# A change to a kernel

A Trainium2 kernel in Tile for eight cores. Each change is traced through the code before it is run; then its result is given, and at the end why.

## The inputs

From the reference program:

~~~python
kernel_name = 'mk_prb_d1_jaxref_r8_6be1d0'
_drawn_inputs = setup_float32
def setup_float32(seed: int=0):
    np.random.seed(seed)
    _w = jnp.asarray
    def _L0_attn_setup():
        import jax, jax.numpy as jnp
        import numpy as np
        import math
        HIDDEN = 128
        HEADS = 16
        HEAD_DIM = HIDDEN // HEADS
        B, S = (2, 256)
        def _xavier(key, shape):
            fan_in, fan_out = (shape[1], shape[0])
            limit = math.sqrt(6.0 / (fan_in + fan_out))
            return jax.random.uniform(key, shape, jnp.float32, -limit, limit)
        key = jax.random.key(0)
        ks = jax.random.split(key, 5)
        x = jax.random.normal(ks[0], (B, S, HIDDEN), jnp.float32)
        Wq = _xavier(ks[1], (HIDDEN, HIDDEN))
        Wk = _xavier(ks[2], (HIDDEN, HIDDEN))
        Wv = _xavier(ks[3], (HIDDEN, HIDDEN))
        Wo = _xavier(ks[4], (HIDDEN, HIDDEN))
        bq = jnp.zeros((HIDDEN,), jnp.float32)
        bk = jnp.zeros((HIDDEN,), jnp.float32)
        bv = jnp.zeros((HIDDEN,), jnp.float32)
        bo = jnp.zeros((HIDDEN,), jnp.float32)
        return {'x': x, 'Wq': Wq, 'bq': bq, 'Wk': Wk, 'bk': bk, 'Wv': Wv, 'bv': bv, 'Wo': Wo, 'bo': bo}
    _L0_attn_in = _L0_attn_setup()
    def _L0_ffn_setup():
        import jax, jax.numpy as jnp
        import numpy as np
        key = jax.random.key(0)
        k1, k2, k3 = jax.random.split(key, 3)
        B, T, D, E = (4, 256, 128, 8)
        x = jax.random.normal(k1, (B, T, D), dtype=jnp.float32)
        gate_w = jax.random.normal(k2, (E, D), dtype=jnp.float32) * (1.0 / np.sqrt(D))
        bound = float(np.sqrt(6.0 / (D + D)))
        We = jax.random.uniform(k3, (E, D, D), dtype=jnp.float32, minval=-bound, maxval=bound)
        return {'x': x, 'gate_w': gate_w, 'We': We}
    _L0_ffn_in = _L0_ffn_setup()
    _d = {'L0_attn_x': _L0_attn_in['x'], 'L0_attn_Wq': _L0_attn_in['Wq'], 'L0_attn_bq': _L0_attn_in['bq'], 'L0_attn_Wk': _L0_attn_in['Wk'], 'L0_attn_bk': _L0_attn_in['bk'], 'L0_attn_Wv': _L0_attn_in['Wv'], 'L0_attn_bv': _L0_attn_in['bv'], 'L0_attn_Wo': _L0_attn_in['Wo'], 'L0_attn_bo': _L0_attn_in['bo'], 'L0_ffn_gate_w': _L0_ffn_in['gate_w'], 'L0_ffn_We': _L0_ffn_in['We']}
    _x0 = _d['L0_attn_x']
    _d['L0_attn_x'] = jax.random.normal(jax.random.fold_in(jax.random.key(0), 1), (32, 256, 128), dtype=_x0.dtype)
    del _x0
    return _d
def setup_float32(seed=0):
    import zlib
    import numpy as np
    out = dict(_drawn_inputs(seed))
    spreads = {'L0_attn_bq': (0.0, 0.582),
     'L0_attn_bk': (0.0, 0.8),
     'L0_attn_bv': (0.0, 0.1),
     'L0_attn_bo': (0.0, 0.1)}
    factors = {}
    for name, (base, spread) in spreads.items():
        noise = np.random.default_rng([zlib.crc32(name.encode()), seed]).standard_normal(out[name].shape)
        drawn = base * np.exp(spread * noise) if base else spread * noise
        out[name] = jnp.asarray(drawn.astype(out[name].dtype))
    for name, factor in factors.items():
        out[name] = (out[name] * factor).astype(out[name].dtype)
    return out
def setup_inputs():
    return {k: jnp.asarray(v).astype(jnp.bfloat16) for k, v in setup_float32(0).items()}
~~~

## The kernel

This version passes the check below.

~~~python
import numpy as np
import ml_dtypes
from concourse import mybir
import concourse.bass as bass
from concourse.libnrt import (
    PhysicalAddress,
    get_dma_mask_from_physical,
    logical_to_physical_core_id,
)
BF = mybir.dt.bfloat16
F32 = mybir.dt.float32
AF = mybir.ActivationFunctionType
OP = mybir.AluOpType
AX = mybir.AxisListType
NEG = -1e30
def input_shard_spec():
    return {"L0_attn_x": (("core_a", "core_b", "hbm"), None, None)}
def bc(ap, axis, n):
    ap = ap.unsqueeze(axis)
    shape = list(ap.shape)
    shape[axis] = n
    return ap.to_broadcast(shape)
def constants():
    p = np.arange(128)
    ident = np.eye(128)
    r = p % 32
    col = np.arange(128)
    maskl = (r[:, None] == (col % 32)[None, :]).astype(np.float64)
    nat = 2 * (r % 16) + r // 16
    maskr = np.where(nat[:, None] > nat[None, 0:32], NEG, 0.0)
    kmask = ((p[:, None] % 32) // 8 == np.arange(128)[None, :] // 32).astype(np.float64)
    vmask = (p[:, None] // 32 == np.arange(4)[None, :]).astype(np.float64)
    selbo = np.zeros((128, 128))
    selbo[9, :] = 1.0
    ones = np.ones((128, 128))
    parts = dict(ident=ident, maskl=maskl, maskr=maskr, kmask=kmask,
                 vmask=vmask, selbo=selbo, ones=ones)
    off, o = {}, 0
    for k, v in parts.items():
        off[k] = (o, o + v.shape[1])
        o += v.shape[1]
    blob = np.concatenate(list(parts.values()), axis=1).astype(ml_dtypes.bfloat16)
    return blob, off
CHUNKS = [[0, 4], [1, 3], [2, 5, 6, 7]]
PIECES = {0: [(0, 128)], 1: [(32, 32), (64, 64)], 2: [(64, 64)], 3: [(96, 32)]}
def kernel(tc, ins, outs):
    nc = tc.nc
    x = ins["L0_attn_x"]
    out = outs[0]
    blob, off = constants()
    blob_d = nc.inline_tensor(blob.view(np.uint8), name="cblob").bitcast(BF)
    NB = blob.shape[1]
    scale = float(1.0 / np.sqrt(8.0))
    nc.scalar.preload_act_table_set("natural_log_exp_and_others")
    wscr = nc.dram_tensor("wscr", [64, 128], BF)
    with tc.sbuf_pool(name="sb", bufs=1) as sb, tc.sbuf_pool(name="eb", bufs=4) as eb, \
            tc.psum_pool(name="ps", bufs=1) as ps:
        def T(shape, dt, name):
            return sb.tile(shape, dt, name=name)
        xt = T([128, 4, 2, 128], BF, "xt")
        cb = T([128, NB], BF, "cb")
        rows = T([10, 128], BF, "rows")
        w4 = T([128, 4, 128], BF, "w4")
        we = T([128, 8, 128], BF, "we")
        C = {k: cb[:, a:b] for k, (a, b) in off.items()}
        rowsA = T([2, 128], BF, "rowsA")
        def xload(b0, b1):
            nc.sync.dma_start(out=xt[:, b0:b1].rearrange("p b t d -> p b (t d)"),
                              in_=x[b0:b1].rearrange("b (p t) d -> p b (t d)", t=2))
        def wload(i, n):
            nc.sync.dma_start(out=w4[:, i], in_=ins["L0_attn_" + n][:, :])
        xload(0, 1)
        nc.sync.dma_start(out=cb[:], in_=blob_d[:, :])
        wload(0, "Wq")
        wload(1, "Wk")
        for i, n in enumerate(["bq", "bk"]):
            nc.sync.dma_start(out=rowsA[i:i + 1, :], in_=ins["L0_attn_" + n][:].unsqueeze(0))
        xload(1, 4)
        nc.gpsimd.dma_start(out=rows[0:8, :], in_=ins["L0_ffn_gate_w"][:, :])
        for i, n in enumerate(["bv", "bo"]):
            nc.gpsimd.dma_start(out=rows[8 + i:9 + i, :], in_=ins["L0_attn_" + n][:].unsqueeze(0))
        wload(2, "Wv")
        wload(3, "Wo")
        nc.sync.dma_start(out=we[:], in_=ins["L0_ffn_We"][:, :, :].rearrange("e d m -> d e m"))
        SA = ps.tile([128, 3, 512], F32, name="SA")
        SB = ps.tile([128, 2, 512], F32, name="SB")
        AV = ps.tile([128, 2, 4, 4, 9], F32, name="AV")
        MI = ps.tile([128, 512], F32, name="MI")
        FV = ps.tile([128, 512], F32, name="FV")
        MIb = MI[:].bitcast(BF).rearrange("p (a b) -> p a b", b=128)
        FVb = FV[:].bitcast(BF).rearrange("p (a b) -> p a b", b=128)
        SBb = SB[:].rearrange("p a b -> p (a b)").bitcast(BF).rearrange("p (a b) -> p a b", b=128)
        stats = T([128, 8, 6], F32, "stats")
        mv = T([128, 8, 2], F32, "mv")
        lnv = T([128, 8], F32, "lnv")
        rstd = T([128, 8], F32, "rstd")
        epsc = T([128, 1], F32, "epsc")
        nc.vector.memset(epsc[:], 1e-5)
        xn = T([128, 8, 128], BF, "xn")
        xT = T([128, 8, 128], BF, "xT")
        xnT = T([128, 4, 8, 2, 16], BF, "xnT")
        wT = T([128, 4, 128], BF, "wT")
        gT = T([128, 8], BF, "gT")
        bT = T([128, 4], F32, "bT")
        bqs = T([128, 1], F32, "bqs")
        bvb = T([128, 128], BF, "bvb")
        QT = T([128, 4, 256], BF, "QT")
        KT = T([128, 4, 8, 32], BF, "KT")
        Kz = T([128, 4, 8, 128], BF, "Kz")
        Vc = T([128, 4, 32, 9], BF, "Vc")
        Vx = T([128, 4, 32, 4, 9], BF, "Vx")
        vm = T([128, 4], F32, "vm")
        at = T([128, 4, 2, 128], BF, "at")
        attnT = T([128, 4, 256], BF, "attnT")
        rec = T([128, 4, 2, 16], F32, "rec")
        xc = T([128, 4, 256], F32, "xc")
        cbc = T([128, 128], F32, "cbc")
        wbt = T([128, 8, 8, 128], BF, "wbt")
        xs = T([128, 8, 8, 128], BF, "xs")
        yo = T([128, 4, 256], BF, "yo")
        recv = T([128, 8, 4, 256], BF, "recv")
        mm = nc.tensor.matmul
        def ln(b):
            for t in range(2):
                i = 2 * b + t
                nc.vector.bn_stats(stats[:, i], xt[:, b, t])
                nc.vector.bn_aggr(mv[:, i], stats[:, i])
            s = slice(2 * b, 2 * b + 2)
            nc.scalar.activation(lnv[:, s], mv[:, s, 1], AF.Ln, bias=epsc[:], scale=1.0)
            nc.scalar.activation(rstd[:, s], lnv[:, s], AF.Exp, scale=-0.5)
            for t in range(2):
                i = 2 * b + t
                nc.vector.tensor_scalar(xn[:, i], xt[:, b, t], mv[:, i, 0:1], rstd[:, i:i + 1],
                                        OP.subtract, OP.mult)
        def xTrans(b):
            for t in range(2):
                nc.tensor.transpose(FVb[:, t], xt[:, b, t], C["ident"])
            nc.scalar.activation(xT[:, 2 * b:2 * b + 2], FVb[:, 0:2], AF.Copy)
        def xnTrans(b):
            for t in range(2):
                nc.tensor.transpose(MIb[:, t], xn[:, 2 * b + t], C["ident"])
            nc.vector.tensor_copy(xnT[:, b].rearrange("d k t p -> d t k p"),
                                  MIb[:, 0:2].rearrange("d t (k p) -> d t k p", p=16))
        def wqk():
            for i in range(2):
                nc.tensor.transpose(SBb[:, i], w4[:, i], C["ident"])
            nc.scalar.activation(wT[:, 0:2], SBb[:, 0:2], AF.Copy)
            nc.tensor.transpose(SBb[:, 8, 0:2], rowsA[:], C["ident"][0:2, 0:2])
            nc.vector.tensor_copy(bT[:, 0:2], SBb[:, 8, 0:2])
            nc.vector.tensor_scalar(bqs[:], bT[:, 0:1], scale, None, OP.mult)
        def wvo():
            for i in range(2, 4):
                nc.tensor.transpose(SBb[:, i], w4[:, i], C["ident"])
            nc.scalar.activation(wT[:, 2:4], SBb[:, 2:4], AF.Copy)
            nc.gpsimd.memset(Vc[:, :, :, 8:9], 1.0)
            nc.vector.tensor_copy(vm[:], C["vmask"])
        def wgate():
            nc.tensor.transpose(FVb[:, 7, 0:10], rows[:], C["ident"][0:10, 0:10])
            nc.vector.tensor_copy(gT[:], FVb[:, 7, 0:8])
            nc.vector.tensor_copy(bT[:, 2:4], FVb[:, 7, 8:10])
        def qk(b):
            r = xnT[:, b].rearrange("d k t p -> d (k t p)")
            mm(MI[:, 0:256], lhsT=wT[:, 0], rhs=r, start=True, stop=True)
            mm(MI[:, 256:512], lhsT=wT[:, 1], rhs=r, start=True, stop=True)
            nc.vector.tensor_scalar(KT[:, b].rearrange("d k p -> d (k p)"), MI[:, 256:512],
                                    bT[:, 1:2], None, OP.add)
            nc.scalar.activation(QT[:, b], MI[:, 0:256], AF.Identity, bias=bqs[:], scale=scale)
            nc.vector.tensor_tensor(Kz[:, b].rearrange("p k (j c) -> p k j c", j=4), bc(KT[:, b], 2, 4),
                                    bc(C["kmask"].rearrange("p (j c) -> p j c", j=4), 1, 8), OP.mult)
        def vproj(b):
            wv = wT[:, 2].rearrange("d (s j e) -> d j s e", s=4, j=4)
            for kb in range(8):
                l = xnT[:, b, kb].rearrange("d t p -> d (t p)")
                for j in range(4):
                    mm(MI[32 * j:32 * j + 32, 32 * kb:32 * kb + 32], lhsT=l, rhs=wv[:, j],
                       start=(kb == 0), stop=(kb == 7), skip_group_check=True)
            nc.vector.tensor_copy(Vc[:, b, :, 0:8], MI[:, 0:256].rearrange("p (a e) -> p a e", e=8))
            for j in range(4):
                nc.gpsimd.tensor_scalar(Vx[:, b, :, j], Vc[:, b], vm[:, j:j + 1], 1.0, OP.mult, OP.mult)
        def gates():
            for i in range(8):
                mm(FV[:, 128 + 8 * i:136 + 8 * i], lhsT=xT[:, i], rhs=gT[:], start=(i == 0), stop=(i == 7),
                   skip_group_check=True)
            mm(FV[:, 192:200], lhsT=C["ones"], rhs=gT[:], start=False, stop=True, skip_group_check=True)
            z0 = T([128, 8, 8], F32, "z0")
            G = T([128, 8], F32, "G")
            nc.vector.tensor_copy(z0[:], FV[:, 128:192])
            nc.vector.tensor_copy(G[:], FV[:, 192:200])
            mg = T([128, 8, 8], F32, "mg")
            v1 = T([128, 8], F32, "v1")
            v2 = T([128, 8], F32, "v2")
            eq = T([128, 8, 8], F32, "eq")
            z2 = T([128, 8, 8], F32, "z2")
            sel = T([128, 8, 8], F32, "sel")
            ez = T([128, 8, 8], F32, "ez")
            sm = T([128, 8], F32, "sm")
            rs = T([128, 8], F32, "rs")
            wb = T([128, 8, 8], BF, "wb")
            V = nc.vector
            V.tensor_tensor(mg[:], bc(mv[:, :, 0], 2, 8), bc(G[:], 1, 8), OP.mult)
            V.tensor_tensor(z0[:], z0[:], mg[:], OP.subtract)
            V.tensor_reduce(v1[:], z0[:], AX.X, OP.max)
            V.tensor_tensor(z0[:], z0[:], bc(v1[:], 2, 8), OP.subtract)
            V.tensor_scalar(eq[:], z0[:], 0.0, -3e38, OP.is_ge, OP.mult)
            V.tensor_tensor(z2[:], z0[:], eq[:], OP.add)
            V.tensor_reduce(v2[:], z2[:], AX.X, OP.max)
            V.tensor_tensor(sel[:], z0[:], bc(v2[:], 2, 8), OP.is_ge)
            V.tensor_tensor(z0[:], z0[:], bc(rstd[:], 2, 8), OP.mult)
            nc.scalar.activation(ez[:], z0[:], AF.Exp)
            V.tensor_tensor(ez[:], ez[:], sel[:], OP.mult)
            V.tensor_reduce(sm[:], ez[:], AX.X, OP.add)
            V.reciprocal(rs[:], sm[:])
            V.tensor_tensor(wb[:], ez[:], bc(rs[:], 2, 8), OP.mult)
            nc.tensor.transpose(FVb[0:64, 6], wb[:].rearrange("p a e -> p (a e)"), C["ident"])
            wts = T([64, 128], BF, "wts")
            V.tensor_copy(wts[:], FVb[0:64, 6])
            nc.sync.dma_start(out=wscr[:, :], in_=wts[:])
            for h in range(4):
                nc.sync.dma_start(
                    out=wbt[:, 2 * h:2 * h + 2].rearrange("p a e q -> p (a e q)"),
                    in_=wscr[16 * h:16 * h + 16, :].rearrange("a q -> (a q)").partition_broadcast(128))
        def xscale(b):
            for i in (2 * b, 2 * b + 1):
                eng = nc.vector if i % 4 != 3 else nc.gpsimd
                eng.tensor_tensor(xs[:, i].rearrange("d e (k p) -> d e k p", p=16),
                                        bc(xnT[:, i // 2, :, i % 2], 1, 8),
                                        wbt[:, i].rearrange("d e (k p) -> d e k p", p=16), OP.mult)
        def resid():
            nc.vector.tensor_copy(bvb[:], bT[:, 2:3].to_broadcast([128, 128]))
            mm(FV[:, 256:384], lhsT=bvb[:], rhs=wT[:, 3], start=True, stop=False)
            mm(FV[:, 256:384], lhsT=C["selbo"][0:10, :], rhs=rows[:], start=False, stop=True)
            nc.vector.tensor_copy(cbc[:], FV[:, 256:384])
            for b in range(4):
                nc.gpsimd.tensor_tensor(xc[:, b].rearrange("p (t d) -> p t d", t=2), xt[:, b],
                                        bc(cbc[:], 1, 2), OP.add)
        def fill(g, chunks):
            st = (SA, SB)[g % 2]
            m = len(chunks)
            os_ = [0] * m
            depth = max(len(CHUNKS[c]) for (_, c, _) in chunks)
            for n in range(depth):
                for i, (b, c, s) in enumerate(chunks):
                    if n >= len(CHUNKS[c]):
                        continue
                    kb = CHUNKS[c][n]
                    W = 256 - 32 * kb
                    R = slice(32 * s, 32 * s + 32)
                    mm(st[:, i, os_[i]:os_[i] + W], lhsT=Kz[R, b, kb], rhs=QT[R, b, 32 * kb:256],
                       start=(n == 0), stop=False, skip_group_check=True)
                for i, (b, c, s) in enumerate(chunks):
                    if n >= len(CHUNKS[c]):
                        continue
                    R = slice(32 * s, 32 * s + 32)
                    mm(st[:, i, os_[i]:os_[i] + 32], lhsT=C["maskl"][R, :], rhs=C["maskr"][R, :],
                       start=False, stop=True, skip_group_check=True)
                    os_[i] += 256 - 32 * CHUNKS[c][n]
            e = eb.tile([128, 3, 384], BF, name="e")
            nc.scalar.activation(e[:, 0:m], st[:, 0:m, 0:384], AF.Exp)
            return e
        def av(chunk, ei):
            b, c, s = chunk
            o = 0
            for kb in CHUNKS[c]:
                for qb in range(kb, 8):
                    p0 = 32 * (qb % 4)
                    q = o + 32 * (qb - kb)
                    mm(AV[p0:p0 + 32, qb // 4, s], lhsT=ei[:, q:q + 32], rhs=Vx[:, b, 4 * kb + s],
                       start=(s == 0 and kb == 0 and qb < 4), stop=False, skip_group_check=True)
                o += 256 - 32 * kb
        def norm(b):
            a = AV[:].rearrange("p t s j e -> p t (s j) e")
            nc.vector.reciprocal(rec[:, b], a[:, :, :, 8])
            for t in range(2):
                nc.vector.tensor_tensor(at[:, b, t].rearrange("p (h e) -> p h e", e=8), a[:, t, :, 0:8],
                                        bc(rec[:, b, t], 2, 8), OP.mult)
        def attnt(b):
            for t in range(2):
                nc.tensor.transpose(MIb[:, t], at[:, b, t], C["ident"])
            nc.vector.tensor_copy(attnT[:, b].rearrange("d (t k p) -> d k t p", t=2, p=16),
                                  MIb[:, 0:2].rearrange("d a (k t p) -> d (a k) t p", t=2, p=16))
        def ffn(b):
            for t in range(2):
                i = 2 * b + t
                o = FV[:, 256 + 128 * t:384 + 128 * t]
                for e in range(8):
                    mm(o, lhsT=xs[:, i, e], rhs=we[:, e], start=(t == 0 and e == 0), stop=False,
                       skip_group_check=True)
        def wo(b):
            for t in range(2):
                o = FV[:, 256 + 128 * t:384 + 128 * t]
                mm(o, lhsT=attnT[:, b, 128 * t:128 * t + 128], rhs=wT[:, 3],
                   start=False, stop=True, skip_group_check=True)
            nc.vector.tensor_tensor(yo[:, b], FV[:, 256:512], xc[:, b], OP.add)
        with tc.collective(replica_groups=[list(range(8))], shared_outs=[recv[:]], sems=4) as cc:
            ln(0)
            wqk()
            xnTrans(0)
            qk(0)
            wvo()
            vproj(0)
            xTrans(0)
            for b in range(1, 4):
                ln(b)
                xTrans(b)
            stream = [(b, c, s) for b in range(4) for c in range(3) for s in range(4)]
            fills, i = [], 0
            while i < 48:
                m = 3 if len(fills) % 2 == 0 else 2
                fills.append(stream[i:i + m])
                i += m
            pend = []
            left = [12] * 4
            def drain(pend):
                for ch, ei in pend:
                    av(ch, ei)
                    b = ch[0]
                    left[b] -= 1
                    if left[b] == 0:
                        norm(b)
                        ffn(b)
                        attnt(b)
                        wo(b)
            for g, ch in enumerate(fills):
                e = fill(g, ch)
                if any(c[1:] == (0, 0) for c in ch):
                    b = ch[0][0]
                    b = [c[0] for c in ch if c[1:] == (0, 0)][0]
                    if b < 3:
                        xnTrans(b + 1)
                        qk(b + 1)
                        vproj(b + 1)
                drain(pend)
                pend = [(c, e[:, i]) for i, c in enumerate(ch)]
                if g == 0:
                    wgate()
                    gates()
                    resid()
                if g in (4, 8, 12, 16):
                    xscale(g // 4 - 1)
            drain(pend)
            ov = out[:, :, :].rearrange("(r b) (p t) d -> p r b (t d)", b=4, t=2)
            for arm in tc.SwitchCoreId([mybir.EngineType.Pool, mybir.EngineType.SP], n=256):
                rank = arm.logical % 8
                me = logical_to_physical_core_id(arm.logical, arm.node_id_4)
                base = arm.logical - rank
                root = logical_to_physical_core_id(base, arm.node_id_4)
                pa = PhysicalAddress.from_phys(root, node_id=arm.node_id_4)
                if rank == 0:
                    masks = [get_dma_mask_from_physical(
                        logical_to_physical_core_id(base + r, arm.node_id_4), root) for r in range(1, 8)]
                    total = sum(bin(m).count("1") for m in masks)
                    cc.wait_entry_barrier(synchronizes=[recv[:]])
                    for b in range(4):
                        nc.sync.dma_start(out=ov[:, 0, b], in_=yo[:, b])
                        cc.wait_inc(cc.sems[b], total, acquire=[recv[:, 1:8, b]])
                        nc.sync.dma_start(out=ov[:, 1:8, b], in_=recv[:, 1:8, b])
                else:
                    mask = get_dma_mask_from_physical(me, root)
                    for b in range(4):
                        cc.remote_dma(recv[:, rank, b], yo[:, b], remote_sem=cc.sems[b], pid=pa.pnc,
                                      routing_id=pa.rid, dma_engine_mask=mask)
~~~

## The check

Each version is built for the chip and then run in the instruction-level simulator with its race detector on. The run must end, and the outputs must be finite and agree with the reference within bounds. A version can fail by a data race, a semaphore race, a deadlock, NaN or inf, wrong values, a read of memory that it has not written, or a refusal by the build. The simulator fills memory that was never written with NaN and refuses most reads of bytes that still belong to an earlier tile. Tile gives a tile its slot at its first write; tiles of one tag take their slots in the order in which the code first writes them, while other ready work may be reordered; a deadlock over slots is found when the kernel is built.

## Change 1, to the kernel above

~~~diff
--- before.py
+++ after.py
@@ -31,7 +31,7 @@
     kmask = ((p[:, None] % 32) // 8 == np.arange(128)[None, :] // 32).astype(np.float64)
     vmask = (p[:, None] // 32 == np.arange(4)[None, :]).astype(np.float64)
     selbo = np.zeros((128, 128))
-    selbo[9, :] = 1.0
+    selbo[8, :] = 1.0
     ones = np.ones((128, 128))
     parts = dict(ident=ident, maskl=maskl, maskr=maskr, kmask=kmask,
                  vmask=vmask, selbo=selbo, ones=ones)
@@ -53,35 +53,35 @@
     scale = float(1.0 / np.sqrt(8.0))
     nc.scalar.preload_act_table_set("natural_log_exp_and_others")
     wscr = nc.dram_tensor("wscr", [64, 128], BF)
-    with tc.sbuf_pool(name="sb", bufs=1) as sb, tc.sbuf_pool(name="eb", bufs=4) as eb, \
+    with tc.sbuf_pool(name="sb", bufs=1) as sb, tc.sbuf_pool(name="eb", bufs=6) as eb, \
             tc.psum_pool(name="ps", bufs=1) as ps:
         def T(shape, dt, name):
             return sb.tile(shape, dt, name=name)
         xt = T([128, 4, 2, 128], BF, "xt")
         cb = T([128, NB], BF, "cb")
-        rows = T([10, 128], BF, "rows")
+        rows = T([9, 128], BF, "rows")
         w4 = T([128, 4, 128], BF, "w4")
         we = T([128, 8, 128], BF, "we")
         C = {k: cb[:, a:b] for k, (a, b) in off.items()}
-        rowsA = T([2, 128], BF, "rowsA")
+        bcol = T([128, 4], BF, "bcol")
         def xload(b0, b1):
             nc.sync.dma_start(out=xt[:, b0:b1].rearrange("p b t d -> p b (t d)"),
                               in_=x[b0:b1].rearrange("b (p t) d -> p b (t d)", t=2))
         def wload(i, n):
             nc.sync.dma_start(out=w4[:, i], in_=ins["L0_attn_" + n][:, :])
+        for i, n in enumerate(["bq", "bk"]):
+            nc.gpsimd.dma_start(out=bcol[:, i:i + 1], in_=ins["L0_attn_" + n][:].unsqueeze(1))
         xload(0, 1)
         nc.sync.dma_start(out=cb[:], in_=blob_d[:, :])
+        wload(1, "Wk")
         wload(0, "Wq")
-        wload(1, "Wk")
-        for i, n in enumerate(["bq", "bk"]):
-            nc.sync.dma_start(out=rowsA[i:i + 1, :], in_=ins["L0_attn_" + n][:].unsqueeze(0))
         xload(1, 4)
-        nc.gpsimd.dma_start(out=rows[0:8, :], in_=ins["L0_ffn_gate_w"][:, :])
-        for i, n in enumerate(["bv", "bo"]):
-            nc.gpsimd.dma_start(out=rows[8 + i:9 + i, :], in_=ins["L0_attn_" + n][:].unsqueeze(0))
         wload(2, "Wv")
+        nc.sync.dma_start(out=rows[0:8, :], in_=ins["L0_ffn_gate_w"][:, :])
         wload(3, "Wo")
         nc.sync.dma_start(out=we[:], in_=ins["L0_ffn_We"][:, :, :].rearrange("e d m -> d e m"))
+        nc.gpsimd.dma_start(out=bcol[:, 2:3], in_=ins["L0_attn_bv"][:].unsqueeze(1))
+        nc.gpsimd.dma_start(out=rows[8:9, :], in_=ins["L0_attn_bo"][:].unsqueeze(0))
         SA = ps.tile([128, 3, 512], F32, name="SA")
         SB = ps.tile([128, 2, 512], F32, name="SB")
         AV = ps.tile([128, 2, 4, 4, 9], F32, name="AV")
@@ -95,7 +95,6 @@
         lnv = T([128, 8], F32, "lnv")
         rstd = T([128, 8], F32, "rstd")
         epsc = T([128, 1], F32, "epsc")
-        nc.vector.memset(epsc[:], 1e-5)
         xn = T([128, 8, 128], BF, "xn")
         xT = T([128, 8, 128], BF, "xT")
         xnT = T([128, 4, 8, 2, 16], BF, "xnT")
@@ -120,53 +119,52 @@
         yo = T([128, 4, 256], BF, "yo")
         recv = T([128, 8, 4, 256], BF, "recv")
         mm = nc.tensor.matmul
-        def ln(b):
-            for t in range(2):
-                i = 2 * b + t
-                nc.vector.bn_stats(stats[:, i], xt[:, b, t])
-                nc.vector.bn_aggr(mv[:, i], stats[:, i])
-            s = slice(2 * b, 2 * b + 2)
+        def ln_stats(b):
+            for t in range(2):
+                nc.vector.bn_stats(stats[:, 2 * b + t], xt[:, b, t])
+            for t in range(2):
+                nc.vector.bn_aggr(mv[:, 2 * b + t], stats[:, 2 * b + t])
+        def ln_rstd(b0, b1):
+            s = slice(2 * b0, 2 * b1)
             nc.scalar.activation(lnv[:, s], mv[:, s, 1], AF.Ln, bias=epsc[:], scale=1.0)
             nc.scalar.activation(rstd[:, s], lnv[:, s], AF.Exp, scale=-0.5)
-            for t in range(2):
-                i = 2 * b + t
-                nc.vector.tensor_scalar(xn[:, i], xt[:, b, t], mv[:, i, 0:1], rstd[:, i:i + 1],
+        def ln_xn(b):
+            for i in (2 * b, 2 * b + 1):
+                nc.vector.tensor_scalar(xn[:, i], xt[:, b, i % 2], mv[:, i, 0:1], rstd[:, i:i + 1],
                                         OP.subtract, OP.mult)
-        def xTrans(b):
-            for t in range(2):
-                nc.tensor.transpose(FVb[:, t], xt[:, b, t], C["ident"])
-            nc.scalar.activation(xT[:, 2 * b:2 * b + 2], FVb[:, 0:2], AF.Copy)
+        def xTrans(b0, b1):
+            n = 2 * (b1 - b0)
+            for i in range(n):
+                nc.tensor.transpose(FVb[:, i], xt[:, b0 + i // 2, i % 2], C["ident"])
+            nc.scalar.activation(xT[:, 2 * b0:2 * b1], FVb[:, 0:n], AF.Copy)
         def xnTrans(b):
             for t in range(2):
                 nc.tensor.transpose(MIb[:, t], xn[:, 2 * b + t], C["ident"])
             nc.vector.tensor_copy(xnT[:, b].rearrange("d k t p -> d t k p"),
                                   MIb[:, 0:2].rearrange("d t (k p) -> d t k p", p=16))
-        def wqk():
-            for i in range(2):
-                nc.tensor.transpose(SBb[:, i], w4[:, i], C["ident"])
-            nc.scalar.activation(wT[:, 0:2], SBb[:, 0:2], AF.Copy)
-            nc.tensor.transpose(SBb[:, 8, 0:2], rowsA[:], C["ident"][0:2, 0:2])
-            nc.vector.tensor_copy(bT[:, 0:2], SBb[:, 8, 0:2])
+        def wtr(i, j):
+            for k in range(i, j):
+                nc.tensor.transpose(SBb[:, k], w4[:, k], C["ident"])
+        def wev(i, j):
+            nc.scalar.activation(wT[:, i:j], SBb[:, i:j], AF.Copy)
+        def bias():
+            nc.vector.tensor_copy(bT[:, 0:2], bcol[:, 0:2])
             nc.vector.tensor_scalar(bqs[:], bT[:, 0:1], scale, None, OP.mult)
-        def wvo():
-            for i in range(2, 4):
-                nc.tensor.transpose(SBb[:, i], w4[:, i], C["ident"])
-            nc.scalar.activation(wT[:, 2:4], SBb[:, 2:4], AF.Copy)
-            nc.gpsimd.memset(Vc[:, :, :, 8:9], 1.0)
-            nc.vector.tensor_copy(vm[:], C["vmask"])
         def wgate():
-            nc.tensor.transpose(FVb[:, 7, 0:10], rows[:], C["ident"][0:10, 0:10])
+            nc.tensor.transpose(FVb[:, 7, 0:8], rows[0:8, :], C["ident"][0:8, 0:8])
             nc.vector.tensor_copy(gT[:], FVb[:, 7, 0:8])
-            nc.vector.tensor_copy(bT[:, 2:4], FVb[:, 7, 8:10])
-        def qk(b):
+        def qk(b, split=False):
             r = xnT[:, b].rearrange("d k t p -> d (k t p)")
+            mm(MI[:, 256:512], lhsT=wT[:, 1], rhs=r, start=True, stop=True)
             mm(MI[:, 0:256], lhsT=wT[:, 0], rhs=r, start=True, stop=True)
-            mm(MI[:, 256:512], lhsT=wT[:, 1], rhs=r, start=True, stop=True)
             nc.vector.tensor_scalar(KT[:, b].rearrange("d k p -> d (k p)"), MI[:, 256:512],
                                     bT[:, 1:2], None, OP.add)
             nc.scalar.activation(QT[:, b], MI[:, 0:256], AF.Identity, bias=bqs[:], scale=scale)
-            nc.vector.tensor_tensor(Kz[:, b].rearrange("p k (j c) -> p k j c", j=4), bc(KT[:, b], 2, 4),
-                                    bc(C["kmask"].rearrange("p (j c) -> p j c", j=4), 1, 8), OP.mult)
+            kz = Kz[:, b].rearrange("p k (j c) -> p k j c", j=4)
+            km = C["kmask"].rearrange("p (j c) -> p j c", j=4)
+            for ks in ([slice(0, 8, 4), slice(1, 4), slice(5, 8)] if split else [slice(0, 8)]):
+                n = len(range(8)[ks])
+                nc.vector.tensor_tensor(kz[:, ks], bc(KT[:, b, ks], 2, 4), bc(km, 1, n), OP.mult)
         def vproj(b):
             wv = wT[:, 2].rearrange("d (s j e) -> d j s e", s=4, j=4)
             for kb in range(8):
@@ -177,14 +175,14 @@
             nc.vector.tensor_copy(Vc[:, b, :, 0:8], MI[:, 0:256].rearrange("p (a e) -> p a e", e=8))
             for j in range(4):
                 nc.gpsimd.tensor_scalar(Vx[:, b, :, j], Vc[:, b], vm[:, j:j + 1], 1.0, OP.mult, OP.mult)
-        def gates():
+        def gates_mm():
             for i in range(8):
                 mm(FV[:, 128 + 8 * i:136 + 8 * i], lhsT=xT[:, i], rhs=gT[:], start=(i == 0), stop=(i == 7),
                    skip_group_check=True)
             mm(FV[:, 192:200], lhsT=C["ones"], rhs=gT[:], start=False, stop=True, skip_group_check=True)
+        def gates():
             z0 = T([128, 8, 8], F32, "z0")
             G = T([128, 8], F32, "G")
-            nc.vector.tensor_copy(z0[:], FV[:, 128:192])
             nc.vector.tensor_copy(G[:], FV[:, 192:200])
             mg = T([128, 8, 8], F32, "mg")
             v1 = T([128, 8], F32, "v1")
@@ -198,7 +196,7 @@
             wb = T([128, 8, 8], BF, "wb")
             V = nc.vector
             V.tensor_tensor(mg[:], bc(mv[:, :, 0], 2, 8), bc(G[:], 1, 8), OP.mult)
-            V.tensor_tensor(z0[:], z0[:], mg[:], OP.subtract)
+            V.tensor_tensor(z0[:], FV[:, 128:192].rearrange("p (a e) -> p a e", e=8), mg[:], OP.subtract)
             V.tensor_reduce(v1[:], z0[:], AX.X, OP.max)
             V.tensor_tensor(z0[:], z0[:], bc(v1[:], 2, 8), OP.subtract)
             V.tensor_scalar(eq[:], z0[:], 0.0, -3e38, OP.is_ge, OP.mult)
@@ -211,6 +209,11 @@
             V.tensor_reduce(sm[:], ez[:], AX.X, OP.add)
             V.reciprocal(rs[:], sm[:])
             V.tensor_tensor(wb[:], ez[:], bc(rs[:], 2, 8), OP.mult)
+            self_wb.append(wb)
+        self_wb = []
+        def wtrans():
+            wb = self_wb[0]
+            V = nc.vector
             nc.tensor.transpose(FVb[0:64, 6], wb[:].rearrange("p a e -> p (a e)"), C["ident"])
             wts = T([64, 128], BF, "wts")
             V.tensor_copy(wts[:], FVb[0:64, 6])
@@ -226,14 +229,14 @@
                                         bc(xnT[:, i // 2, :, i % 2], 1, 8),
                                         wbt[:, i].rearrange("d e (k p) -> d e k p", p=16), OP.mult)
         def resid():
-            nc.vector.tensor_copy(bvb[:], bT[:, 2:3].to_broadcast([128, 128]))
+            nc.vector.tensor_copy(bvb[:], bcol[:, 2:3].to_broadcast([128, 128]))
             mm(FV[:, 256:384], lhsT=bvb[:], rhs=wT[:, 3], start=True, stop=False)
-            mm(FV[:, 256:384], lhsT=C["selbo"][0:10, :], rhs=rows[:], start=False, stop=True)
+            mm(FV[:, 256:384], lhsT=C["selbo"][0:9, :], rhs=rows[:], start=False, stop=True)
             nc.vector.tensor_copy(cbc[:], FV[:, 256:384])
             for b in range(4):
                 nc.gpsimd.tensor_tensor(xc[:, b].rearrange("p (t d) -> p t d", t=2), xt[:, b],
                                         bc(cbc[:], 1, 2), OP.add)
-        def fill(g, chunks):
+        def fill_mm(g, chunks):
             st = (SA, SB)[g % 2]
             m = len(chunks)
             os_ = [0] * m
@@ -254,9 +257,12 @@
                     mm(st[:, i, os_[i]:os_[i] + 32], lhsT=C["maskl"][R, :], rhs=C["maskr"][R, :],
                        start=False, stop=True, skip_group_check=True)
                     os_[i] += 256 - 32 * CHUNKS[c][n]
-            e = eb.tile([128, 3, 384], BF, name="e")
-            nc.scalar.activation(e[:, 0:m], st[:, 0:m, 0:384], AF.Exp)
-            return e
+            return None
+        def fill_exp(g, chunks, es):
+            st = (SA, SB)[g % 2]
+            m = len(chunks)
+            es[g] = eb.tile([128, 3, 384], BF, name="e")
+            nc.scalar.activation(es[g][:, 0:m], st[:, 0:m, 0:384], AF.Exp)
         def av(chunk, ei):
             b, c, s = chunk
             o = 0
@@ -291,53 +297,86 @@
                 mm(o, lhsT=attnT[:, b, 128 * t:128 * t + 128], rhs=wT[:, 3],
                    start=False, stop=True, skip_group_check=True)
             nc.vector.tensor_tensor(yo[:, b], FV[:, 256:512], xc[:, b], OP.add)
+        stream = [(b, c, s) for b in range(4) for c in range(3) for s in range(4)]
+        fills, i = [], 0
+        while i < 48:
+            m = 3 if len(fills) % 2 == 0 else 2
+            fills.append(stream[i:i + m])
+            i += m
+        es = {}
+        hold = []
+        left = [12] * 4
+        done = []
+        def flush():
+            while hold:
+                ch, ei = hold[0]
+                if ch[0] > 0 and left[ch[0] - 1] == 0 and (ch[0] - 1) not in done:
+                    return
+                hold.pop(0)
+                av(ch, ei)
+                left[ch[0]] -= 1
+        def finish_norm():
+            for b in range(4):
+                if left[b] == 0 and b not in done:
+                    norm(b)
+                    done.append(b)
+        BG = {
+            0: [lambda: xnTrans(1), lambda: (wgate(), gates_mm()), lambda: (ln_stats(2), ln_stats(3), ln_rstd(2, 4))],
+            1: [lambda: qk(1), gates],
+            2: [lambda: vproj(1)],
+            3: [resid, lambda: (ln_xn(2), ln_xn(3)), wtrans],
+            4: [lambda: xnTrans(2)],
+            5: [lambda: qk(2)],
+            6: [lambda: vproj(2)],
+            7: [lambda: attnt(0)],
+            8: [lambda: xnTrans(3)],
+            9: [lambda: qk(3)],
+            10: [lambda: vproj(3), lambda: xscale(0)],
+            11: [lambda: xscale(1)],
+            12: [lambda: attnt(1), lambda: ffn(0), lambda: xscale(2)],
+            13: [lambda: wo(0), lambda: xscale(3)],
+            14: [lambda: ffn(1), lambda: wo(1)],
+            16: [lambda: ffn(2), lambda: attnt(2)],
+            17: [lambda: wo(2)],
+            18: [lambda: ffn(3)],
+        }
         with tc.collective(replica_groups=[list(range(8))], shared_outs=[recv[:]], sems=4) as cc:
-            ln(0)
-            wqk()
-            xnTrans(0)
-            qk(0)
-            wvo()
-            vproj(0)
-            xTrans(0)
-            for b in range(1, 4):
-                ln(b)
-                xTrans(b)
-            stream = [(b, c, s) for b in range(4) for c in range(3) for s in range(4)]
-            fills, i = [], 0
-            while i < 48:
-                m = 3 if len(fills) % 2 == 0 else 2
-                fills.append(stream[i:i + m])
-                i += m
-            pend = []
-            left = [12] * 4
-            def drain(pend):
-                for ch, ei in pend:
-                    av(ch, ei)
-                    b = ch[0]
-                    left[b] -= 1
-                    if left[b] == 0:
-                        norm(b)
-                        ffn(b)
-                        attnt(b)
-                        wo(b)
-            for g, ch in enumerate(fills):
-                e = fill(g, ch)
-                if any(c[1:] == (0, 0) for c in ch):
-                    b = ch[0][0]
-                    b = [c[0] for c in ch if c[1:] == (0, 0)][0]
-                    if b < 3:
-                        xnTrans(b + 1)
-                        qk(b + 1)
-                        vproj(b + 1)
-                drain(pend)
-                pend = [(c, e[:, i]) for i, c in enumerate(ch)]
-                if g == 0:
-                    wgate()
-                    gates()
-                    resid()
-                if g in (4, 8, 12, 16):
-                    xscale(g // 4 - 1)
-            drain(pend)
+            with tc.manual_schedule():
+                nc.vector.memset(epsc[:], 1e-5)
+                nc.gpsimd.memset(Vc[:, :, :, 8:9], 1.0)
+                ln_stats(0)
+                ln_rstd(0, 1)
+                xTrans(0, 1)
+                wtr(0, 2)
+                ln_xn(0)
+                bias()
+                nc.vector.tensor_copy(vm[:], C["vmask"])
+                xnTrans(0)
+                wev(0, 2)
+                qk(0, True)
+                xTrans(1, 4)
+                ln_stats(1)
+                fill_mm(0, fills[0])
+                wtr(2, 4)
+                wev(2, 4)
+                ln_rstd(1, 2)
+                ln_xn(1)
+                vproj(0)
+                for g, ch in enumerate(fills):
+                    fill_exp(g, ch, es)
+                    if g + 1 < len(fills):
+                        fill_mm(g + 1, fills[g + 1])
+                    finish_norm()
+                    if g > 0:
+                        hold.extend((c, es[g - 1][:, i]) for i, c in enumerate(fills[g - 1]))
+                        flush()
+                    for fn in BG.get(g, []):
+                        fn()
+                hold.extend((c, es[len(fills) - 1][:, i]) for i, c in enumerate(fills[-1]))
+                flush()
+                finish_norm()
+                attnt(3)
+                wo(3)
             ov = out[:, :, :].rearrange("(r b) (p t) d -> p r b (t d)", b=4, t=2)
             for arm in tc.SwitchCoreId([mybir.EngineType.Pool, mybir.EngineType.SP], n=256):
                 rank = arm.logical % 8
~~~

### Trace

1. The diff in order.
- `selbo[8, :] = 1.0` moves the selector row.
- `eb` goes from 4 to 6 slots.
- `rows` shrinks to 9 partitions. `rowsA` is replaced by `bcol` [128, 4] BF.
- The loads change order and queue. bq, bk and bv now land as columns of `bcol`.
- `epsc`, the `Vc` ones and `vm` are set later.
- `ln` splits in three. `xTrans` takes a range, up to FVb[:, 0:6]. `wqk`/`wvo` become `wtr`/`wev`/`bias`.
- `wgate` transposes 8 rows. `qk` swaps its matmuls and may split `Kz`.
- `gates` splits into `gates_mm`, `gates` and `wtrans` (FV bank). `resid` reads `bcol`.
- `fill` splits into `fill_mm` and `fill_exp`.
- `drain` becomes `hold`/`flush`/`finish_norm` with a `BG` table. All of it sits in `tc.manual_schedule()`.

2. Bias operands. Are all bytes read also written? `bias()` reads `bcol[:, 0:2]`, and columns 0 and 1 come from the bq and bk DMAs with a [128, 1] source. `resid` reads `bcol[:, 2:3]`, filled from bv. Column 3 is never read. `bT[:, 2:4]` is no longer written, and its old reader in `resid` has moved to `bcol`. The DMAs move 2-byte elements at 2-byte addresses, which the Trainium skill's SBUF page accepts as aligned. They are slow, but no rule printed here refuses them.

3. Does the selector still pick bo? `rows[0:8]` holds the gate weights and `rows[8:9]` holds bo. `C["selbo"][0:9, :]` is one only in row 8, so the product is bo on every output partition. K is 9 on both operands. The first matmul gives bv times `wT[:, 3]` with start=True, and the second adds. The values are as before.

4. `wgate`: `rows[0:8, :]` with an 8×8 identity gives [128, 8] in FVb[:, 7, 0:8], an even, unit-step count, so the paired writes of a bf16 transpose land correctly. `gT` takes all eight columns.

5. Prologue order. `epsc` is set before `ln_rstd(0, 1)`. `ln_stats(0)` writes mv 0 and 1; `ln_rstd` reads slice 0:2; `ln_xn(0)` follows. `wtr(0, 2)` precedes `wev(0, 2)`, and `bias()` precedes `qk(0, True)`, which reads `bqs` and `bT[:, 1:2]`. `xnTrans(0)` also comes first. `wtr(2, 4)` and `wev(2, 4)` use SB while `fill_mm(0)` uses SA, and they precede `vproj(0)`, which needs `wT[:, 2]`. `vm` and the `Vc` ones are set before it too. `fill_mm(1)`, which takes SB, comes only in iteration 0, after `wev(2, 4)`.

6. `Kz` split: slice(0, 8, 4) gives kb 0 and 4, then 1 to 3, then 5 to 7. Counts are 2, 3 and 3, so all eight blocks are covered once. Each piece has shape [128, n, 4, 32] on all three operands. `fills[0]` needs only kb 0 and 4, written by the first piece.

7. `xTrans(1, 4)`: n = 6, sources xt[1,0] through xt[3,1], destination `xT[:, 2:8]`. FVb[:, 0:6] is fp32 columns 0 to 383, inside one bank. Batch 0 filled `xT[:, 0:2]`, so `gates_mm` has all eight.

8. Could FV be overwritten between `gates_mm` (g=0) and `gates` (g=1)? The scores lie in columns 128:200. Between them the BG entries are `xnTrans(1)` earlier, LN work, and `qk(1)`, which uses MI. The fills use SA/SB and `av` uses AV. Nothing else writes FV. `gates` then reads all of mv and rstd: `ln_rstd(1, 2)` ran in the prologue and `ln_rstd(2, 4)` in g=0. The new `V.tensor_tensor(z0[:], FV...` has one PSUM input and one SBUF input, which the PSUM page permits.

9. g=3: `resid` opens and closes its group in FV 256:384 and is copied to `cbc`. `wtrans` then writes FVb[0:64, 6], columns 384:448, and clears bits with no group open. `self_wb[0]` was appended at g=1. The wscr write and wbt reads stand in the same order, and `xscale(0)` comes at g=10.

10. Does a `first_mm` clear an unfinished ffn group? ffn(0) is at 12, wo(0) at 13; ffn(1) and wo(1) at 14; ffn(2) at 16, wo(2) at 17; ffn(3) at 18, wo(3) after the loop. No transpose into FV falls within any pair: `attnt` uses MIb. The single start at t=0, e=0 clears the bank, so columns 384:512 are first overwritten and then added to. xscale runs at 10, 11, 12 and 13, before ffn at 12, 14, 16 and 18.

11. Fills by hand: 9 pairs of 3+2 make 45, then 3, so 19 fills, g = 0 to 18. Fill 0 has chunks 0–2, fill 4 has 10–12, fill 9 has 23–24, fill 14 has 35–37, fill 18 has 45–47. Iteration g runs exp(g) and then the matmuls of g+1 in the other buffer; its old contents were read by exp(g-1), issued earlier. At g=18 there is no next fill.

12. Is each batch ready? Chunk 12 is in fill 4, issued in iteration 3; qk(1) ran at g=1. Chunk 24 is in fill 9, issued in 8; qk(2) ran at 5. Chunk 36 is in fill 14, issued in 13; qk(3) ran at 9. xnTrans(2) at 4 and xnTrans(3) at 8 follow `ln_xn` at 3. vproj(1), (2) and (3) at 2, 6 and 10 precede the matching `av` calls.

13. AV reuse is the sharp place: can batch 1's start=True come before norm(0)? Iteration 5 flushes chunks 10 and 11; left[0] becomes 0. Chunk 12 meets `left[ch[0] - 1] == 0 and (ch[0] - 1) not in done` and returns unpopped. Iteration 6 calls `finish_norm()`, emitting norm(0), and then flushes. attnt(0) is at 7. Batch 1 ends at chunk 23, flushed in iteration 10; norm at 11, attnt(1) at 12. Batch 2 ends at chunk 35 in iteration 15; norm in 16, ahead of BG's attnt(2). Batch 3 ends in the final flush, followed by `finish_norm()`, `attnt(3)` and `wo(3)`. Order within `hold` is kept, so chunk (0, 0) always clears first.

14. Slots: in iteration 6 the live `e` tiles are at most fills 4, 5 and 6. The tile for g+6 needs `av` of g, emitted by iteration g+2. Six slots leave no cycle. For two-chunk fills only `e[:, 0:2]` is written and read.

15. MI: xnTrans, qk, vproj and attnt run one after another in program order, each evacuated before the next writer. Every dependency points backwards in program order, so in-order queues cannot cycle. What `manual_schedule` does inside is not printed; if it only fixes the order and leaves semaphores to the framework, the cross-engine PSUM accesses stay ordered.

16. Added space is two slots of 2,304 bytes, against a total near 115 KB. The collective tail is unchanged and `yo` is complete for all four batches.

17. No fault was found. The riskiest access is the AV overwrite at a batch border, closed by the return in `flush` with `finish_norm` ahead of it. Residual doubt rests on the unseen `manual_schedule` and the column DMAs. The forecast is that the version will pass.

Verdict before the run: it passes the check (chance of passing: 86 in 100).

### Result

The version passed the check.

## Why change 1 passed

A near version read memory that it had not written, or went out of bounds:

~~~text
concourse.bass_interp.WorkerFailure: Worker process crashed during simulation: 1 (exit code 1), 2 (exit code 1), 3 (exit code 1), 4 (exit code 1), 5 (exit code 1), 6 (exit code 1), 7 (exit code 1), 8 (exit code 1)
Worker 1 raised RuntimeError: Attempt to read data for sbuf tensor mv_129 (id: 13) accessed memory that's partially uninitialized
(The other workers' errors are in this exception's `raised`, and on stderr.)
~~~

From that version to this one:

~~~diff
--- before.py
+++ after.py
@@ -322,7 +322,7 @@
                     done.append(b)
         BG = {
-            0: [lambda: xnTrans(1), lambda: (wgate(), gates_mm())],
+            0: [lambda: xnTrans(1), lambda: (wgate(), gates_mm()), lambda: (ln_stats(2), ln_stats(3), ln_rstd(2, 4))],
             1: [lambda: qk(1), gates],
-            2: [lambda: vproj(1), lambda: (ln_stats(2), ln_stats(3), ln_rstd(2, 4))],
+            2: [lambda: vproj(1)],
             3: [resid, lambda: (ln_xn(2), ln_xn(3)), wtrans],
             4: [lambda: xnTrans(2)],
~~~

The break that the near version shows lies in the split of `ln` into parts that run at different trips. `gates` reads every row of two statistics tiles: `bc(mv[:, :, 0], 2, 8)` takes all eight rows of `mv`, and `bc(rstd[:], 2, 8)` all eight of `rstd`. Rows 0 to 3 are written before the loop, those of `mv` by `ln_stats(0)` and `ln_stats(1)`, those of `rstd` by `ln_rstd(0, 1)` and `ln_rstd(1, 2)`. Rows 4 to 7 have one writer, the last entry of trip 0: `(ln_stats(2), ln_stats(3), ln_rstd(2, 4))`. `gates` is in trip 1, after it.

The near version put that entry in trip 2, after `1: [lambda: qk(1), gates]`. Half of `mv` was then unwritten when `gates` came, and the message bears that out for `mv_129`: "partially uninitialized". The message names the tile but not the reader; the code leaves only the `mg` multiply, the one line of `gates` that reads `mv`, because each `ln_rstd` and `ln_xn` call follows the `ln_stats` of its own rows in the near version too. `rstd` rows 4 to 7 were unwritten there too, for the later `z0` multiply (not run).

In the kernel before the change, `ln(b)` for `b` in 1 to 3 stood ahead of the whole fill loop. The deciding rule, that a read of unwritten memory fails, is the check's and the message's; the order comes from the code.

On a chip. No chip run of this version is shown, and a pass in the simulator leaves that open.

The trace in hindsight. The forecast was right. Step 8 decided it: it saw that `gates` reads "all of mv and rstd" and placed `ln_rstd(2, 4)` in g=0, ahead of g=1. It did not name `ln_stats(2)` and `ln_stats(3)`, which write those rows of `mv` in the same entry.

Step 1 is false where it says "`epsc`, the `Vc` ones and `vm` are set later": only `epsc` is. The `Vc` memset and the `vm` copy stood in `wvo`, after `qk(0)`, and now precede `xnTrans(0)`. Nothing rested on this.

The recounts hold: 19 fills, batch borders in fills 4, 9 and 14, and 2,304 bytes per `e` slot. Step 17 left open the column DMAs and the unprinted inside of `manual_schedule`; the pass settles both for the build and the simulator only.

To carry over. When a per-batch routine is split and its parts are spread over a table of trips, list for each reader of a whole tile the trip that writes each row, and check that the last such trip comes before the reader.
